# A change to a kernel

A Trainium2 kernel in raw Bass. Each change is traced through the code before it is run; then its result is given, and at the end why.

## The inputs

From the reference program:

~~~python
kernel_name = 'mk_cond_resid_d2_seqx_r2_54c91c'
~~~

The reference program's inputs, by name, type and shape:

~~~text
x: float32 [8, 1024, 512]
itok_B_0_8: int32 [8]
itok_B_0_63: int32 [8]
L0_cond_W1: float32 [10, 512, 128]
L0_cond_b1: float32 [10, 128]
L0_cond_W2: float32 [10, 128, 512]
L0_cond_b2: float32 [10, 512]
L0_cond_gamma: float32 [10, 512]
L0_cond_beta: float32 [10, 512]
L1_cond_W: float32 [64, 512, 512]
L1_cond_b: float32 [64, 512]
~~~

## The kernel

This version passes the check below. Parts that the changes do not touch are left out, as marked.

~~~python
from contextlib import ExitStack
import concourse.bass as bass
from concourse import mybir
P = 128
def cond_resid_kernel(nc, x_rows, x_cols, l0_ids, l1_ids, w1_all, w2_all, b2_all, b1_cols,
                      ln_cols, w_all, b_cols, out_cols):
    f32, f32r, i32 = mybir.dt.float32, mybir.dt.float32r, mybir.dt.int32
    ALU = mybir.AluOpType
    ACT = mybir.ActivationFunctionType
    ds = bass.ds
    SAMPLES = l0_ids.shape[1]
    D = x_rows.shape[1]
    A = w1_all.shape[1]
    KC = D // P
    BLOCK = KC
    NB = BLOCK * P
    TILES = x_rows.shape[0] // P
    PER = TILES // SAMPLES
    BLOCKS = TILES // BLOCK
    assert A == P and NB == 512 and D == 512 and PER == 2 * BLOCK
    EPS = 1e-05
    LOAD_COLS, LOAD_ROWS = 10, 6
    XHI, XLO, UP = 7, 6, 5
    BIAS_ROWS = 3
    DOWN = 0
    NORM = -1
    OUT = -7
    FINISH = -8
    LAST = TILES - 1 - FINISH
    PLAIN_UP, PLAIN_DOWN = 2 * PER, PER
    OPEN = 11
    WARM_UPS = 20
    def there(i):
        return 0 <= i < TILES
    def w_part(s):
        m, part = s // PER, s % PER - (3 if s // PER == 0 else 2)
        return m, part if 0 <= m < SAMPLES and -1 <= part < KC else None
    def turned(s):
        first = {1: s - 5, 2: s - 4}.get(s % BLOCK, -1)
        return (first, first + 1) if there(first) else ()
    with ExitStack() as ctx:
        def sb(name, shape, dt=f32):
            return ctx.enter_context(nc.sbuf_tensor(name, shape, dt))
        def ps(name):
            return ctx.enter_context(nc.psum_tensor(name, [P, 512], f32))
        def sem(name):
            return ctx.enter_context(nc.semaphore(name))
        XC, XR, WR, OS = 16, 8, 8, 4
        xT = sb("xT", [P, XC, NB])
        xrow = sb("xrow", [P, XR, D])
        xT_hi = sb("xT_hi", [P, KC, NB], f32r)
        xT_lo = sb("xT_lo", [P, KC, NB], f32r)
        hT = sb("hT", [P, 2, NB])
        hT_hi = sb("hT_hi", [P, 2, NB], f32r)
        hT_lo = sb("hT_lo", [P, 2, NB], f32r)
        y = sb("y", [P, WR, D])
        x1T_hi = sb("x1T_hi", [P, WR, NB], f32r)
        x1T_lo = sb("x1T_lo", [P, WR, NB], f32r)
        out_sb = sb("out_sb", [P, OS, NB])
        w1 = sb("w1", [P, 2, KC, A])
        w2 = sb("w2", [P, 2, D])
        w = sb("w", [P, KC, D])
        w1_hi = sb("w1_hi", [P, 2, KC, A], f32r)
        w1_lo = sb("w1_lo", [P, 2, KC, A], f32r)
        w2_hi = sb("w2_hi", [P, 2, D], f32r)
        w2_lo = sb("w2_lo", [P, 2, D], f32r)
        w_hi = sb("w_hi", [P, 2, KC, D], f32r)
        w_lo = sb("w_lo", [P, 2, KC, D], f32r)
        b2_rows = sb("b2_rows", [P, 2, D])
        b1 = sb("b1", [P, SAMPLES])
# ... lines 71 to 85 left out
        h_ps = [ps(f"h_ps{k}") for k in range(2)]
        down_ps = [ps(f"down_ps{k}") for k in range(2)]
        turn_ps = [ps(f"turn_ps{k}") for k in range(2)]
# ... lines 89 to 95 left out
        w1_first_in = [sem(f"w1_first_in{k}") for k in range(KC)]
        w1_in = [sem(f"w1_in{k}") for k in range(2)]
# ... lines 98 to 100 left out
        gamma_beta_in = [sem(f"gamma_beta_in{m}") for m in range(SAMPLES)]
        b_in = [sem(f"b_in{m}") for m in range(SAMPLES)]
        up_done, down_done, turn_done, out_done = (sem(n) for n in ("up_done", "down_done", "turn_done", "out_done"))
        xhi_done, xlo_done = sem("xhi_done"), sem("xlo_done")
        relu_done, hhi_done, hlo_done = sem("relu_done"), sem("hhi_done"), sem("hlo_done")
        rowbias_done, y_done = sem("rowbias_done"), sem("y_done")
        stats_done, mean_var_done, std_done, rstd0_done, newton_done, rstd_done, shift_done, norm_done = (
            sem(n) for n in ("stats_done", "mean_var_done", "std_done", "rstd0_done", "newton_done", "rstd_done",
                             "shift_done", "norm_done"))
        merge_done, x1hi_done, x1lo_done, final_done = (
            sem(n) for n in ("merge_done", "x1hi_done", "x1lo_done", "final_done"))
        w1hi_done, w1lo_done, w2hi_done, w2lo_done, diag_done, whi_done, wlo_done = (
            sem(n) for n in ("w1hi_done", "w1lo_done", "w2hi_done", "w2lo_done", "diag_done", "whi_done", "wlo_done"))
        ident_zero, ident_done, eps_done = (sem(n) for n in ("ident_zero", "ident_done", "eps_done"))
        def wait_cols(engine, i):
            if i < KC:
                engine.wait_ge(first_cols_in[i], 16)
            else:
                pair, slots = i // 2, XC // 2
                before = 0 if pair % slots < KC // 2 else 1
                engine.wait_ge(cols_in[pair % slots], 16 * (pair // slots + before))
        block = ctx.enter_context(nc.Block())
        @block.sync
        def _(sp):
            row0 = {0: sp.value_load(l0_ids[0:1, 0:1], min_val=0, max_val=w1_all.shape[0] // D - 1)}
            row1 = {}
            def l0_row(m, rows):
                if m not in row0:
                    if m == 1:
                        sp.wait_ge(ids0_in, 16)
                    row0[m] = sp.value_load(ids0[0:1, m:m + 1], min_val=0, max_val=w1_all.shape[0] // D - 1)
                return sp.snap(row0[m] * rows)
            def l1_row(m, rows):
                if m not in row1:
                    if m == 0:
                        sp.wait_ge(ids1_in, 16)
                    row1[m] = sp.value_load(ids1[0:1, m:m + 1], min_val=0, max_val=w_all.shape[0] // D - 1)
                return sp.snap(row1[m] * rows)
            def load_w1(m):
                row = l0_row(m, D)
                if 2 <= m < 4:
                    sp.wait_ge(up_done, PER * (m - 1))
                if m >= 4:
                    sp.wait_ge(w1lo_done, m - 3)
                sp.dma_start(w1[:, m % 2], w1_all[ds(row, D), :].rearrange("(k p) a -> p k a", p=P)
                             ).then_inc(w1_in[m % 2], 16)
            def load_first_w1(k):
                row = l0_row(0, D)
                sp.dma_start(w1[:, 0, k], w1_all[ds(row + k * P, P), :]).then_inc(w1_first_in[k], 16)
            def load_w2(m):
                row = l0_row(m, A)
                if m == 2:
                    sp.wait_ge(down_done, PER)
                if m >= 3:
                    sp.wait_ge(w2lo_done, m - 2)
                sp.dma_start(w2[:, m % 2], w2_all[ds(row, A), :]).then_inc(w2_in[m % 2], 16)
            def load_w(m):
                row = l1_row(m, D)
                if m >= 1:
                    sp.wait_ge(wlo_done, KC * m)
                sp.dma_start(w[:], w_all[ds(row, D), :].rearrange("(k p) n -> p k n", p=P)).then_inc(w_in, 16)
            def load_b1(m):
                row = l0_row(m, P)
                sp.dma_start(b1[:, m:m + 1], b1_cols[ds(row, P), :]).then_inc(b1_in[m], 16)
            def load_b2(m):
                row = l0_row(m, 1)
                if m >= 2:
                    sp.wait_ge(rowbias_done, PER * (m - 1))
                sp.dma_start(b2_rows[:, m % 2, :], b2_all[ds(row, 1), :].to_broadcast([P, D])
                             ).then_inc(b2_in[m % 2], 16)
            def load_gamma_beta(m):
                row = l0_row(m, P)
                sp.dma_start(gamma_beta[:, m, :], ln_cols[ds(row, P), :]).then_inc(gamma_beta_in[m], 16)
            def load_b(m):
                row = l1_row(m, P)
                sp.dma_start(b[:, m, :], b_cols[ds(row, P), :]).then_inc(b_in[m], 16)
            def load_cols(i):
                m, half, k = i // PER, (i // BLOCK) % 2, i % KC
                if i >= XC:
                    sp.wait_ge(merge_done, i + 2 - XC)
                sp.dma_start(xT[:, i % XC:i % XC + 2, :],
                             x_cols[m * D + k * P:m * D + (k + 2) * P, half * NB:(half + 1) * NB]
                             .rearrange("(c p) n -> p c n", p=P)).then_inc(cols_in[i // 2 % (XC // 2)], 16)
            def load_rows(i):
                if i >= XR:
                    sp.wait_ge(y_done, i + 2 - XR)
                sp.dma_start(xrow[:, i % XR:i % XR + 2, :],
                             x_rows[i * P:(i + 2) * P, :].rearrange("(t p) d -> p t d", p=P)
                             ).then_inc(rows_in[i // 2 % (XR // 2)], 16)
            def store(i):
                m, half, k = i // PER, (i // BLOCK) % 2, i % KC
                sp.wait_ge(final_done, i + 1)
                sp.dma_start(out_cols[m * D + k * P:m * D + (k + 1) * P, half * NB:(half + 1) * NB],
                             out_sb[:, i % OS, :]).then_inc(stored[i % OS], 16)
            def opening():
                load_first_w1(0)
                load_first_w1(1)
                load_b1(0)
                load_b2(0)
                load_first_w1(2)
                load_first_w1(3)
                load_rows(0)
                load_w2(0)
                load_rows(2)
                load_w(0)
                load_cols(4)
                load_w1(1)
                load_cols(6)
                load_w2(1)
                load_cols(8)
                load_rows(4)
                load_b(0)
                load_gamma_beta(0)
                load_cols(10)
                load_rows(6)
                load_cols(12)
                load_b1(1)
                load_w1(2)
                load_b2(1)
                load_cols(14)
                load_rows(8)
                load_gamma_beta(1)
            def step(s):
                if s % 2 == 0 and XC <= s + LOAD_COLS < TILES:
                    load_cols(s + LOAD_COLS)
                if (s + 12) % PER == 0 and 3 <= (s + 12) // PER < SAMPLES:
                    load_w1((s + 12) // PER)
                if (s + 9) % PER == 0 and 2 <= (s + 9) // PER < SAMPLES:
                    load_w2((s + 9) // PER)
                    load_b1((s + 9) // PER)
                if (s + 8) % PER == 0 and 2 <= (s + 8) // PER < SAMPLES:
                    load_b2((s + 8) // PER)
                if (s + 3) % PER == 0 and 2 <= (s + 3) // PER < SAMPLES:
                    load_gamma_beta((s + 3) // PER)
                if s % 2 == 0 and there(s + LOAD_ROWS):
                    load_rows(s + LOAD_ROWS)
                if (s + 1) % PER == 0 and 1 <= (s + 1) // PER < SAMPLES:
                    load_w((s + 1) // PER)
                if s % PER == 2 and PER <= s < TILES:
                    load_b(s // PER)
                if there(s + FINISH):
                    store(s + FINISH)
            opening()
            for s in range(4, LAST + 1):
                step(s)
            for k in range(OS):
                sp.wait_ge(stored[k], 16 * (TILES // OS))
        @block.scalar
        def _(act):
            def load_first_cols(k):
                nc.scalar.dma_start(xT[:, k, :], x_cols[k * P:(k + 1) * P, 0:NB]).then_inc(first_cols_in[k], 16)
            def load_ids():
                nc.scalar.dma_start(ids0[:], l0_ids).then_inc(ids0_in, 16)
                nc.scalar.dma_start(ids1[:], l1_ids).then_inc(ids1_in, 16)
            def load_table():
                act.wait_ge(eps_done, 1)
                nc.scalar.activation(table[:], eps[:], ACT.Sqrt)
            def x_hi(i):
                wait_cols(act, i)
                if i >= PLAIN_UP + KC:
                    act.wait_ge(up_done, i - KC + 1)
                nc.scalar.copy(xT_hi[:, i % KC, :], xT[:, i % XC, :]).then_inc(xhi_done, 1)
            def w1_high(m):
                act.wait_ge(w1_in[m % 2], 16 * ((m + 1) // 2))
                if m >= 4:
                    act.wait_ge(up_done, PER * (m - 1))
                nc.scalar.copy(w1_hi[:, m % 2], w1[:, m % 2]).then_inc(w1hi_done, 1)
            def w2_high(m):
                act.wait_ge(w2_in[m % 2], 16 * (m // 2 + 1))
                if m >= 3:
                    act.wait_ge(down_done, PER * (m - 1))
                nc.scalar.copy(w2_hi[:, m % 2], w2[:, m % 2]).then_inc(w2hi_done, 1)
            def w_high(m, k):
                act.wait_ge(diag_done, m + 1)
                if m >= 2:
                    act.wait_ge(out_done, PER * (m - 1))
                nc.scalar.copy(w_hi[:, m % 2, k], w[:, k]).then_inc(whi_done, 1)
            def relu(blk):
                m = blk // 2
                act.wait_ge(up_done, BLOCK * (blk + 1))
                if blk % 2 == 0:
                    act.wait_ge(b1_in[m], 16)
                if 2 <= blk < 4:
                    act.wait_ge(down_done, BLOCK * (blk - 1))
                if blk >= 4:
                    act.wait_ge(hlo_done, blk - 3)
                nc.scalar.activation(hT[:, blk % 2, :], h_ps[blk % 2][:], ACT.Relu, bias=b1[:, m:m + 1]
                                     ).then_inc(relu_done, 1)
            def h_high(blk):
                act.wait_ge(relu_done, blk + 1)
                if blk >= 4:
                    act.wait_ge(down_done, BLOCK * (blk - 1))
                nc.scalar.copy(hT_hi[:, blk % 2, :], hT[:, blk % 2, :]).then_inc(hhi_done, 1)
            def standard(i):
                r = i % WR
                act.wait_ge(mean_var_done, i + 1)
                nc.scalar.activation(std[:, r:r + 1], mean_var[:, r, 1:2], ACT.Sqrt, bias=eps[:]
                                     ).then_inc(std_done, 1)
            def normalise(i):
                r = slice(i % WR, i % WR + 1)
                act.wait_ge(shift_done, i + 1)
                nc.scalar.activation(y[:, i % WR, :], y[:, i % WR, :], ACT.Identity, bias=shift[:, r],
                                     scale=rstd[:, r]).then_inc(norm_done, 1)
            def x1_high(i):
                beta = KC + i % KC
                act.wait_ge(merge_done, i + 1)
                if i >= WR:
                    act.wait_ge(out_done, BLOCK * (i // BLOCK - 1))
                nc.scalar.activation(x1T_hi[:, i % WR, :], turn_ps[i % 2][:], ACT.Identity,
                                     bias=gamma_beta[:, i // PER, beta:beta + 1]).then_inc(x1hi_done, 1)
            def finish(i):
                act.wait_ge(out_done, i + 1)
                if i % PER == 0:
                    act.wait_ge(b_in[i // PER], 16)
                if i >= OS:
                    act.wait_ge(stored[i % OS], 16 * (i // OS))
                nc.scalar.activation(out_sb[:, i % OS, :], out_ps[i % 2][:], ACT.Identity,
                                     bias=b[:, i // PER, i % KC:i % KC + 1]).then_inc(final_done, 1)
            def opening():
                for k in range(KC):
                    load_first_cols(k)
                load_ids()
                load_table()
                relu(0)
                standard(0)
                standard(1)
                standard(2)
                w_high(0, 0)
                normalise(0)
                w_high(0, 1)
                standard(3)
                w_high(0, 2)
                normalise(1)
                normalise(2)
                w2_high(1)
                normalise(3)
                relu(1)
                x1_high(0)
                x1_high(1)
                w_high(0, 3)
                x1_high(2)
                relu(2)
                x1_high(3)
                standard(4)
                h_high(2)
                w1_high(2)
                standard(5)
                finish(0)
                standard(6)
                normalise(4)
                standard(7)
                normalise(5)
                normalise(6)
                normalise(7)
                finish(1)
                x_hi(16)
                x1_high(4)
                x1_high(5)
                standard(8)
                standard(9)
                x1_high(6)
                x_hi(17)
                w_high(1, 0)
                x1_high(7)
                relu(3)
                finish(2)
                standard(10)
                normalise(8)
                h_high(3)
                normalise(9)
            def step(s):
                for i in turned(s):
                    x1_high(i)
                if there(s + FINISH):
                    finish(s + FINISH)
                if (s + UP) % BLOCK == BLOCK - 1 and there(s + UP):
                    relu((s + UP) // BLOCK)
                if there(s + XHI):
                    x_hi(s + XHI)
                if (s + UP) % BLOCK == BLOCK - 1 and there(s + UP):
                    h_high((s + UP) // BLOCK)
                if there(s + NORM):
                    normalise(s + NORM)
                m, part = s // PER, s % PER
                if part == 0 and m + 1 < SAMPLES:
                    w1_high(m + 1)
                if part == 4 and m + 1 < SAMPLES:
                    w2_high(m + 1)
                m, k = w_part(s)
                if k is not None and k >= 0:
                    w_high(m, k)
                if there(s + DOWN):
                    standard(s + DOWN)
# ... lines 394 to 397 left out
        def _(dve):
            nc.vector.memset(eps[:], EPS).then_inc(eps_done, 1)
            def add_rows(i):
                dve.wait_ge(down_done, i + 1)
                dve.wait_ge(rowbias_done, i + 1)
                if i >= WR:
                    dve.wait_ge(turn_done, BLOCK * (i // BLOCK - 1))
                nc.vector.tensor_tensor(y[:, i % WR, :], down_ps[i % 2][:], xrow[:, i % XR, :], ALU.add
                                        ).then_inc(y_done, 1)
            def statistics(i):
                dve.wait_ge(y_done, i + 1)
                nc.vector.bn_stats(stats[:, i % WR, :], y[:, i % WR, :]).then_inc(stats_done, 1)
            def mean_variance(i):
                dve.wait_ge(stats_done, i + 1)
                nc.vector.bn_aggr(mean_var[:, i % WR, :], stats[:, i % WR, :]).then_inc(mean_var_done, 1)
            def rstd_start(i):
                r = slice(i % WR, i % WR + 1)
                dve.wait_ge(std_done, i + 1)
                nc.vector.tensor_scalar(neg_half_var[:, r], mean_var[:, i % WR, 1:2], -0.5, -0.5 * EPS,
                                        ALU.mult, ALU.add)
                nc.vector.reciprocal(rstd0[:, r], std[:, r]).then_inc(rstd0_done, 1)
            def rstd_newton(i):
                r = slice(i % WR, i % WR + 1)
                dve.wait_ge(rstd0_done, i + 1)
                nc.vector.tensor_scalar(newton[:, r], neg_half_var[:, r], rstd0[:, r], rstd0[:, r],
                                        ALU.mult, ALU.mult).then_inc(newton_done, 1)
            def rstd_end(i):
                r = slice(i % WR, i % WR + 1)
                dve.wait_ge(newton_done, i + 1)
                nc.vector.tensor_scalar(rstd[:, r], newton[:, r], 1.5, rstd0[:, r], ALU.add, ALU.mult
                                        ).then_inc(rstd_done, 1)
            def mean_shift(i):
                r = slice(i % WR, i % WR + 1)
                dve.wait_ge(rstd_done, i + 1)
                nc.vector.tensor_scalar(shift[:, r], mean_var[:, i % WR, 0:1], rstd[:, r], -1.0,
                                        ALU.mult, ALU.mult).then_inc(shift_done, 1)
            def merge(i):
                gamma = i % KC
                dve.wait_ge(turn_done, i + 1)
                if i % PER == 0:
                    dve.wait_ge(gamma_beta_in[i // PER], 16)
                nc.vector.scalar_tensor_tensor(turn_ps[i % 2][:], turn_ps[i % 2][:],
                                               gamma_beta[:, i // PER, gamma:gamma + 1],
                                               xT[:, i % XC, :], ALU.mult, ALU.add).then_inc(merge_done, 1)
            def x1_low(i):
                beta = KC + i % KC
                dve.wait_ge(x1hi_done, i + 1)
                nc.vector.scalar_tensor_tensor(x1T_lo[:, i % WR, :], turn_ps[i % 2][:],
                                               gamma_beta[:, i // PER, beta:beta + 1],
                                               x1T_hi[:, i % WR, :].bitcast(f32),
                                               ALU.add, ALU.subtract).then_inc(x1lo_done, 1)
            def opening():
                add_rows(0)
# ... lines 451 to 535 left out
                mean_shift(9)
                mean_variance(10)
                x1_low(7)
            def step(s):
                tiles = turned(s)
                if tiles:
                    for i in tiles:
                        merge(i)
                    if there(s + NORM):
                        rstd_start(s + NORM)
                        rstd_newton(s + NORM)
                    if there(s + DOWN):
                        add_rows(s + DOWN)
                    if there(s + NORM):
                        rstd_end(s + NORM)
                    for i in tiles:
                        x1_low(i)
                    if there(s + NORM):
                        mean_shift(s + NORM)
                    if there(s + DOWN):
                        statistics(s + DOWN)
                    if there(s + DOWN):
                        mean_variance(s + DOWN)
                    return
                if there(s + DOWN) and s % BLOCK != 0:
                    add_rows(s + DOWN)
                if there(s + NORM):
                    rstd_start(s + NORM)
                    rstd_newton(s + NORM)
                if there(s + NORM):
                    rstd_end(s + NORM)
                    mean_shift(s + NORM)
                if there(s + DOWN) and s % BLOCK == 0:
                    add_rows(s + DOWN)
                if there(s + DOWN):
                    statistics(s + DOWN)
                    mean_variance(s + DOWN)
            opening()
            for s in range(OPEN, LAST + 1):
                step(s)
        @block.gpsimd
        def _(pool):
            nc.gpsimd.memset(ident[:], 0.0).then_inc(ident_zero, 1)
            pool.wait_ge(ident_zero, 1)
            nc.gpsimd.affine_select(out=ident[:], in_=ident[:], compare_op=ALU.not_equal, fill=1.0, base=0,
                                    pattern=[[-1, P]], channel_multiplier=1).then_inc(ident_done, 1)
            def bias_rows(i):
                m = i // PER
                pool.wait_ge(rows_in[i // 2 % (XR // 2)], 16 * (i // XR + 1))
                if i % PER == 0:
                    pool.wait_ge(b2_in[m % 2], 16 * (m // 2 + 1))
                nc.gpsimd.tensor_tensor(xrow[:, i % XR, :], xrow[:, i % XR, :], b2_rows[:, m % 2, :],
                                        ALU.add).then_inc(rowbias_done, 1)
            def x_lo(i):
                pool.wait_ge(xhi_done, i - PLAIN_UP + 1)
                nc.gpsimd.tensor_tensor(xT_lo[:, i % KC, :], xT[:, i % XC, :],
                                        xT_hi[:, i % KC, :].bitcast(f32), ALU.subtract).then_inc(xlo_done, 1)
            def h_low(blk):
                pool.wait_ge(hhi_done, blk - 1)
                nc.gpsimd.tensor_tensor(hT_lo[:, blk % 2, :], hT[:, blk % 2, :],
                                        hT_hi[:, blk % 2, :].bitcast(f32), ALU.subtract).then_inc(hlo_done, 1)
            def w1_low(m):
                pool.wait_ge(w1hi_done, m - 1)
                nc.gpsimd.tensor_tensor(w1_lo[:, m % 2], w1[:, m % 2], w1_hi[:, m % 2].bitcast(f32),
                                        ALU.subtract).then_inc(w1lo_done, 1)
            def w2_low(m):
                pool.wait_ge(w2hi_done, m)
                nc.gpsimd.tensor_tensor(w2_lo[:, m % 2], w2[:, m % 2], w2_hi[:, m % 2].bitcast(f32),
                                        ALU.subtract).then_inc(w2lo_done, 1)
            def w_diagonal(m):
                pool.wait_ge(w_in, 16 * (m + 1))
                diagonal = w[:].rearrange("p k (j c) -> p (k j) c", c=P)[:, 0:KC * KC:KC + 1, :]
                nc.gpsimd.tensor_tensor(diagonal, diagonal, ident[:].unsqueeze(1).to_broadcast([P, KC, P]),
                                        ALU.add).then_inc(diag_done, 1)
            def w_low(m, k):
                pool.wait_ge(whi_done, KC * m + k + 1)
                nc.gpsimd.tensor_tensor(w_lo[:, m % 2, k], w[:, k], w_hi[:, m % 2, k].bitcast(f32),
                                        ALU.subtract).then_inc(wlo_done, 1)
            def opening():
                bias_rows(0)
                bias_rows(1)
                bias_rows(2)
                bias_rows(3)
                w_diagonal(0)
                w_low(0, 0)
                w_low(0, 1)
                w_low(0, 2)
                bias_rows(4)
                bias_rows(5)
                bias_rows(6)
                w_low(0, 3)
                bias_rows(7)
                h_low(2)
                w2_low(1)
                bias_rows(8)
                w1_low(2)
                bias_rows(9)
                bias_rows(10)
                bias_rows(11)
                x_lo(16)
                w_diagonal(1)
                bias_rows(12)
                x_lo(17)
                bias_rows(13)
                h_low(3)
                w_low(1, 0)
            def step(s):
                if OPEN + XLO < s + XLO < TILES:
                    x_lo(s + XLO)
                if there(s + BIAS_ROWS):
                    bias_rows(s + BIAS_ROWS)
                if (s + UP) % BLOCK == BLOCK - 1 and there(s + UP):
                    h_low((s + UP) // BLOCK)
                m, part = s // PER, s % PER
                if part == 0 and m + 1 < SAMPLES:
                    w1_low(m + 1)
                if part == 4 and m + 1 < SAMPLES:
                    w2_low(m + 1)
                m, k = w_part(s)
                if k == -1:
                    w_diagonal(m)
                elif k is not None:
                    w_low(m, k)
            pool.wait_ge(ident_done, 1)
            opening()
            for s in range(OPEN, TILES):
                step(s)
        @block.tensor
        def _(pe):
            def product(out, terms, first=True, last=True):
                for n, (lhsT, rhs) in enumerate(terms):
                    mm = nc.tensor.matmul(out, lhsT, rhs, start=first and n == 0,
                                          stop=last and n == len(terms) - 1)
                return mm
            def up(i):
                k, blk, m = i % KC, i // BLOCK, i // PER
                if i < PLAIN_UP:
                    wait_cols(pe, i)
                    if i < KC:
                        pe.wait_ge(w1_first_in[k], 16)
                    if i == PER:
                        pe.wait_ge(w1_in[1], 16)
                else:
                    pe.wait_ge(xlo_done, i - PLAIN_UP + 1)
                    if i % PER == 0:
                        pe.wait_ge(w1lo_done, m - 1)
                if k == 0 and blk >= 2:
                    pe.wait_ge(relu_done, blk - 1)
                if i < PLAIN_UP:
                    terms = [(w1[:, m, k], xT[:, i % XC, :])]
                else:
                    hi, lo = w1_hi[:, m % 2, k], w1_lo[:, m % 2, k]
                    terms = [(hi, xT_hi[:, k]), (lo, xT_hi[:, k]), (hi, xT_lo[:, k])]
                product(h_ps[blk % 2][:], terms, first=k == 0, last=k == KC - 1).then_inc(up_done, 1)
            def down(i):
                blk, m = i // BLOCK, i // PER
                rows = slice((i % BLOCK) * P, (i % BLOCK + 1) * P)
                if i < PLAIN_DOWN:
                    if i % BLOCK == 0:
                        pe.wait_ge(relu_done, blk + 1)
                    if i == 0:
                        pe.wait_ge(w2_in[0], 16)
                else:
                    if i % BLOCK == 0:
                        pe.wait_ge(hlo_done, blk - 1)
                    if i % PER == 0:
                        pe.wait_ge(w2lo_done, m)
                if i >= 2:
                    pe.wait_ge(y_done, i - 1)
                if i < PLAIN_DOWN:
                    terms = [(hT[:, blk % 2, rows], w2[:, 0, :])]
                else:
                    hi, lo = hT_hi[:, blk % 2, rows], hT_lo[:, blk % 2, rows]
                    terms = [(hi, w2_hi[:, m % 2]), (hi, w2_lo[:, m % 2]), (lo, w2_hi[:, m % 2])]
                product(down_ps[i % 2][:], terms).then_inc(down_done, 1)
            def turn(i):
                k, blk = i % KC, i // BLOCK
                if k == 0:
                    pe.wait_ge(norm_done, BLOCK * (blk + 1))
                if i >= 2 and i % 2 == 0:
                    pe.wait_ge(x1lo_done, i)
                for t in range(BLOCK):
                    mm = nc.tensor.transpose(turn_ps[i % 2][:, t * P:(t + 1) * P],
                                             y[:, (blk * BLOCK + t) % WR, k * P:(k + 1) * P], ident[:])
                mm.then_inc(turn_done, 1)
            def out(i):
                j, blk, m = i % KC, i // BLOCK, i // PER
                if i % PER == 0:
                    pe.wait_ge(wlo_done, KC * (m + 1))
                if j == 0:
                    pe.wait_ge(x1lo_done, BLOCK * (blk + 1))
                if i >= 2:
                    pe.wait_ge(final_done, i - 1)
                cols = slice(j * P, (j + 1) * P)
                terms = []
                for k in range(KC):
                    hi, lo = w_hi[:, m % 2, k, cols], w_lo[:, m % 2, k, cols]
                    x1 = (blk * BLOCK + k) % WR
                    terms += [(hi, x1T_hi[:, x1]), (lo, x1T_hi[:, x1]), (hi, x1T_lo[:, x1])]
                product(out_ps[i % 2][:], terms).then_inc(out_done, 1)
            def opening():
                for i in range(BLOCK):
                    up(i)
                down(0)
                down(1)
                down(2)
                down(3)
                up(4)
                up(5)
                up(6)
                up(7)
                up(8)
                up(9)
                turn(0)
                turn(1)
                down(4)
                down(5)
                up(10)
                down(6)
                turn(2)
                turn(3)
                up(11)
                up(12)
                up(13)
                down(7)
                out(0)
                down(8)
                up(14)
                down(9)
                out(1)
                turn(4)
                turn(5)
                up(15)
                out(2)
                turn(6)
                turn(7)
                down(10)
                out(3)
            def step(s):
                for i in turned(s):
                    turn(i)
                if there(s + DOWN):
                    down(s + DOWN)
                if there(s + UP):
                    up(s + UP)
                if there(s + OUT):
                    out(s + OUT)
            pe.wait_ge(ident_done, 1)
            for _ in range(WARM_UPS):
                nc.tensor.matmul(turn_ps[0][:, :P], ident[:], ident[:], start=True, stop=True)
# ... lines 786 to 788 left out
def kernel(x, itok_B_0_8, itok_B_0_63, L0_cond_W1, L0_cond_b1, L0_cond_W2, L0_cond_b2, L0_cond_gamma,
# ... lines 790 to 794 left out
    S, R, D = x.shape
    def columns(a):
        a = np.asarray(a)
        return a.reshape(a.shape[0], -1, P).transpose(0, 2, 1).reshape(a.shape[0] * P, -1)
    arrays = {
        "x_rows": x.reshape(S * R, D),
        "x_cols": x.transpose(0, 2, 1).reshape(S * D, R),
        "l0_ids": np.asarray(itok_B_0_8).reshape(1, S),
        "l1_ids": np.asarray(itok_B_0_63).reshape(1, S),
# ... lines 804 to 813 left out
    args = [nc.dram_tensor(n, a.shape, mybir.dt.from_np(a.dtype), kind="ExternalInput").ap()
            for n, a in arrays.items()]
    out = nc.dram_tensor("out_cols", (S * D, R), mybir.dt.float32, kind="ExternalOutput").ap()
# ... lines 817 to 821 left out
~~~

## The check

Each version is built for the chip and then run in the instruction-level simulator with its race detector on. The run must end, and the outputs must be finite and agree with the reference within bounds. A version can fail by a data race, a semaphore race, a deadlock, NaN or inf, wrong values, a read of memory that it has not written, or a refusal by the build. The simulator fills memory that was never written with NaN and refuses most reads of bytes that still belong to an earlier tile.

## Change 1, to the kernel above

~~~diff
--- before.py
+++ after.py
@@ -19,15 +19,16 @@
     BLOCKS = TILES // BLOCK
     assert A == P and NB == 512 and D == 512 and PER == 2 * BLOCK
     EPS = 1e-05
-    LOAD_COLS, LOAD_ROWS = 10, 6
-    XHI, XLO, UP = 7, 6, 5
+    LOAD_COLS, LOAD_ROWS = 8, 6
+    UP = 5
     BIAS_ROWS = 3
     DOWN = 0
     NORM = -1
-    OUT = -7
-    FINISH = -8
-    LAST = TILES - 1 - FINISH
-    PLAIN_UP, PLAIN_DOWN = 2 * PER, PER
+    OUT = -9
+    LAST = TILES - OUT
+    PLAIN_DOWN = PER
+    SQUARED = 2 * BLOCK
+    Q = 32
     OPEN = 11
     WARM_UPS = 20
     def there(i):
@@ -35,9 +36,15 @@
     def w_part(s):
         m, part = s // PER, s % PER - (3 if s // PER == 0 else 2)
         return m, part if 0 <= m < SAMPLES and -1 <= part < KC else None
-    def turned(s):
-        first = {1: s - 5, 2: s - 4}.get(s % BLOCK, -1)
-        return (first, first + 1) if there(first) else ()
+    def merged(s):
+        first = {3: s - 7, 0: s - 6}.get(s % BLOCK, -1)
+        return (first, first + 1) if first >= SQUARED and there(first) else ()
+    def out_of(s):
+        i = {10: 3, 11: 4, 12: 5, 13: -1, 14: 6, 15: -1, 16: 7}.get(s, s + OUT)
+        return i if there(i) else None
+    def moved(s):
+        blk = (s - 5) // BLOCK
+        return blk if s % BLOCK == 1 and SQUARED <= blk * BLOCK < TILES else None
     with ExitStack() as ctx:
         def sb(name, shape, dt=f32):
             return ctx.enter_context(nc.sbuf_tensor(name, shape, dt))
@@ -48,20 +55,18 @@
         XC, XR, WR, OS = 16, 8, 8, 4
         xT = sb("xT", [P, XC, NB])
         xrow = sb("xrow", [P, XR, D])
-        xT_hi = sb("xT_hi", [P, KC, NB], f32r)
-        xT_lo = sb("xT_lo", [P, KC, NB], f32r)
         hT = sb("hT", [P, 2, NB])
         hT_hi = sb("hT_hi", [P, 2, NB], f32r)
         hT_lo = sb("hT_lo", [P, 2, NB], f32r)
         y = sb("y", [P, WR, D])
+        squares = sb("squares", [P, 2, D // Q, P])
+        normT = sb("normT", [P, KC, NB])
         x1T_hi = sb("x1T_hi", [P, WR, NB], f32r)
         x1T_lo = sb("x1T_lo", [P, WR, NB], f32r)
         out_sb = sb("out_sb", [P, OS, NB])
         w1 = sb("w1", [P, 2, KC, A])
         w2 = sb("w2", [P, 2, D])
         w = sb("w", [P, KC, D])
-        w1_hi = sb("w1_hi", [P, 2, KC, A], f32r)
-        w1_lo = sb("w1_lo", [P, 2, KC, A], f32r)
         w2_hi = sb("w2_hi", [P, 2, D], f32r)
         w2_lo = sb("w2_lo", [P, 2, D], f32r)
         w_hi = sb("w_hi", [P, 2, KC, D], f32r)
@@ -101,7 +106,8 @@
         gamma_beta_in = [sem(f"gamma_beta_in{m}") for m in range(SAMPLES)]
         b_in = [sem(f"b_in{m}") for m in range(SAMPLES)]
         up_done, down_done, turn_done, out_done = (sem(n) for n in ("up_done", "down_done", "turn_done", "out_done"))
-        xhi_done, xlo_done = sem("xhi_done"), sem("xlo_done")
+        square_done = sem("square_done")
+        moved_in = [sem(f"moved_in{q}") for q in range(KC)]
         relu_done, hhi_done, hlo_done = sem("relu_done"), sem("hhi_done"), sem("hlo_done")
         rowbias_done, y_done = sem("rowbias_done"), sem("y_done")
         stats_done, mean_var_done, std_done, rstd0_done, newton_done, rstd_done, shift_done, norm_done = (
@@ -109,8 +115,8 @@
                              "shift_done", "norm_done"))
         merge_done, x1hi_done, x1lo_done, final_done = (
             sem(n) for n in ("merge_done", "x1hi_done", "x1lo_done", "final_done"))
-        w1hi_done, w1lo_done, w2hi_done, w2lo_done, diag_done, whi_done, wlo_done = (
-            sem(n) for n in ("w1hi_done", "w1lo_done", "w2hi_done", "w2lo_done", "diag_done", "whi_done", "wlo_done"))
+        w2hi_done, w2lo_done, diag_done, whi_done, wlo_done = (
+            sem(n) for n in ("w2hi_done", "w2lo_done", "diag_done", "whi_done", "wlo_done"))
         ident_zero, ident_done, eps_done = (sem(n) for n in ("ident_zero", "ident_done", "eps_done"))
         def wait_cols(engine, i):
             if i < KC:
@@ -138,10 +144,8 @@
                 return sp.snap(row1[m] * rows)
             def load_w1(m):
                 row = l0_row(m, D)
-                if 2 <= m < 4:
+                if m >= 2:
                     sp.wait_ge(up_done, PER * (m - 1))
-                if m >= 4:
-                    sp.wait_ge(w1lo_done, m - 3)
                 sp.dma_start(w1[:, m % 2], w1_all[ds(row, D), :].rearrange("(k p) a -> p k a", p=P)
                              ).then_inc(w1_in[m % 2], 16)
             def load_first_w1(k):
@@ -192,6 +196,13 @@
                 sp.wait_ge(final_done, i + 1)
                 sp.dma_start(out_cols[m * D + k * P:m * D + (k + 1) * P, half * NB:(half + 1) * NB],
                              out_sb[:, i % OS, :]).then_inc(stored[i % OS], 16)
+            def move(blk):
+                sp.wait_ge(square_done, BLOCK * (blk + 1) - SQUARED)
+                sp.wait_ge(merge_done, BLOCK * blk)
+                for q in range(KC):
+                    for j in range(KC):
+                        source = squares[Q * q:Q * (q + 1), blk % 2].rearrange("a (k j) r -> a k j r", j=KC)[:, :, j, :]
+                        sp.dma_start(normT[Q * j:Q * (j + 1), :, q * P:(q + 1) * P], source).then_inc(moved_in[q], 16)
             def opening():
                 load_first_w1(0)
                 load_first_w1(1)
@@ -221,6 +232,8 @@
                 load_rows(8)
                 load_gamma_beta(1)
             def step(s):
+                if moved(s) is not None:
+                    move(moved(s))
                 if s % 2 == 0 and XC <= s + LOAD_COLS < TILES:
                     load_cols(s + LOAD_COLS)
                 if (s + 12) % PER == 0 and 3 <= (s + 12) // PER < SAMPLES:
@@ -238,8 +251,8 @@
                     load_w((s + 1) // PER)
                 if s % PER == 2 and PER <= s < TILES:
                     load_b(s // PER)
-                if there(s + FINISH):
-                    store(s + FINISH)
+                if s >= 8 and out_of(s - 1) is not None:
+                    store(out_of(s - 1))
             opening()
             for s in range(4, LAST + 1):
                 step(s)
@@ -255,16 +268,6 @@
             def load_table():
                 act.wait_ge(eps_done, 1)
                 nc.scalar.activation(table[:], eps[:], ACT.Sqrt)
-            def x_hi(i):
-                wait_cols(act, i)
-                if i >= PLAIN_UP + KC:
-                    act.wait_ge(up_done, i - KC + 1)
-                nc.scalar.copy(xT_hi[:, i % KC, :], xT[:, i % XC, :]).then_inc(xhi_done, 1)
-            def w1_high(m):
-                act.wait_ge(w1_in[m % 2], 16 * ((m + 1) // 2))
-                if m >= 4:
-                    act.wait_ge(up_done, PER * (m - 1))
-                nc.scalar.copy(w1_hi[:, m % 2], w1[:, m % 2]).then_inc(w1hi_done, 1)
             def w2_high(m):
                 act.wait_ge(w2_in[m % 2], 16 * (m // 2 + 1))
                 if m >= 3:
@@ -284,8 +287,11 @@
                     act.wait_ge(down_done, BLOCK * (blk - 1))
                 if blk >= 4:
                     act.wait_ge(hlo_done, blk - 3)
-                nc.scalar.activation(hT[:, blk % 2, :], h_ps[blk % 2][:], ACT.Relu, bias=b1[:, m:m + 1]
-                                     ).then_inc(relu_done, 1)
+                by_tile, by_column = hT[:, blk % 2, :], h_ps[blk % 2][:]
+                if blk * BLOCK >= SQUARED:
+                    by_tile = by_tile.rearrange("a (t q r) -> a q t r", t=BLOCK, q=KC)
+                    by_column = by_column.rearrange("a (q t r) -> a q t r", q=KC, t=BLOCK)
+                nc.scalar.activation(by_tile, by_column, ACT.Relu, bias=b1[:, m:m + 1]).then_inc(relu_done, 1)
             def h_high(blk):
                 act.wait_ge(relu_done, blk + 1)
                 if blk >= 4:
@@ -343,7 +349,6 @@
                 x1_high(3)
                 standard(4)
                 h_high(2)
-                w1_high(2)
                 standard(5)
                 finish(0)
                 standard(6)
@@ -353,13 +358,11 @@
                 normalise(6)
                 normalise(7)
                 finish(1)
-                x_hi(16)
                 x1_high(4)
                 x1_high(5)
                 standard(8)
                 standard(9)
                 x1_high(6)
-                x_hi(17)
                 w_high(1, 0)
                 x1_high(7)
                 relu(3)
@@ -369,21 +372,17 @@
                 h_high(3)
                 normalise(9)
             def step(s):
-                for i in turned(s):
-                    x1_high(i)
-                if there(s + FINISH):
-                    finish(s + FINISH)
+                if out_of(s - 1) is not None:
+                    finish(out_of(s - 1))
+                if there(s + NORM):
+                    normalise(s + NORM)
                 if (s + UP) % BLOCK == BLOCK - 1 and there(s + UP):
                     relu((s + UP) // BLOCK)
-                if there(s + XHI):
-                    x_hi(s + XHI)
+                for i in merged(s):
+                    x1_high(i)
                 if (s + UP) % BLOCK == BLOCK - 1 and there(s + UP):
                     h_high((s + UP) // BLOCK)
-                if there(s + NORM):
-                    normalise(s + NORM)
                 m, part = s // PER, s % PER
-                if part == 0 and m + 1 < SAMPLES:
-                    w1_high(m + 1)
                 if part == 4 and m + 1 < SAMPLES:
                     w2_high(m + 1)
                 m, k = w_part(s)
@@ -400,8 +399,10 @@
             def add_rows(i):
                 dve.wait_ge(down_done, i + 1)
                 dve.wait_ge(rowbias_done, i + 1)
-                if i >= WR:
+                if WR <= i < WR + SQUARED:
                     dve.wait_ge(turn_done, BLOCK * (i // BLOCK - 1))
+                if i >= WR + SQUARED:
+                    dve.wait_ge(square_done, i - WR - SQUARED + 1)
                 nc.vector.tensor_tensor(y[:, i % WR, :], down_ps[i % 2][:], xrow[:, i % XR, :], ALU.add
                                         ).then_inc(y_done, 1)
             def statistics(i):
@@ -431,12 +432,23 @@
                 dve.wait_ge(rstd_done, i + 1)
                 nc.vector.tensor_scalar(shift[:, r], mean_var[:, i % WR, 0:1], rstd[:, r], -1.0,
                                         ALU.mult, ALU.mult).then_inc(shift_done, 1)
+            def square(i):
+                blk, t = i // BLOCK, i % BLOCK
+                dve.wait_ge(norm_done, i + 1)
+                nc.vector.transpose(squares[:, blk % 2, :, t * Q:(t + 1) * Q], y[:, i % WR, :]).then_inc(square_done, 1)
             def merge(i):
-                gamma = i % KC
-                dve.wait_ge(turn_done, i + 1)
+                gamma, blk = i % KC, i // BLOCK
+                if i < SQUARED:
+                    dve.wait_ge(turn_done, i + 1)
+                else:
+                    dve.wait_ge(x1lo_done, i - 1)
+                    if i % BLOCK == 0:
+                        for q in range(KC):
+                            dve.wait_ge(moved_in[q], 16 * KC * (blk + 1 - SQUARED // BLOCK))
                 if i % PER == 0:
                     dve.wait_ge(gamma_beta_in[i // PER], 16)
-                nc.vector.scalar_tensor_tensor(turn_ps[i % 2][:], turn_ps[i % 2][:],
+                normed = turn_ps[i % 2][:] if i < SQUARED else normT[:, i % KC, :]
+                nc.vector.scalar_tensor_tensor(turn_ps[i % 2][:], normed,
                                                gamma_beta[:, i // PER, gamma:gamma + 1],
                                                xT[:, i % XC, :], ALU.mult, ALU.add).then_inc(merge_done, 1)
             def x1_low(i):
@@ -536,40 +548,26 @@
                 mean_shift(9)
                 mean_variance(10)
                 x1_low(7)
+                square(8)
+                square(9)
             def step(s):
-                tiles = turned(s)
-                if tiles:
-                    for i in tiles:
-                        merge(i)
-                    if there(s + NORM):
-                        rstd_start(s + NORM)
-                        rstd_newton(s + NORM)
-                    if there(s + DOWN):
-                        add_rows(s + DOWN)
-                    if there(s + NORM):
-                        rstd_end(s + NORM)
-                    for i in tiles:
-                        x1_low(i)
-                    if there(s + NORM):
-                        mean_shift(s + NORM)
-                    if there(s + DOWN):
-                        statistics(s + DOWN)
-                    if there(s + DOWN):
-                        mean_variance(s + DOWN)
-                    return
-                if there(s + DOWN) and s % BLOCK != 0:
-                    add_rows(s + DOWN)
                 if there(s + NORM):
                     rstd_start(s + NORM)
                     rstd_newton(s + NORM)
+                if there(s + DOWN):
+                    add_rows(s + DOWN)
                 if there(s + NORM):
                     rstd_end(s + NORM)
                     mean_shift(s + NORM)
-                if there(s + DOWN) and s % BLOCK == 0:
-                    add_rows(s + DOWN)
+                for i in merged(s):
+                    merge(i)
                 if there(s + DOWN):
                     statistics(s + DOWN)
                     mean_variance(s + DOWN)
+                for i in merged(s):
+                    x1_low(i)
+                if there(s + NORM):
+                    square(s + NORM)
             opening()
             for s in range(OPEN, LAST + 1):
                 step(s)
@@ -586,18 +584,10 @@
                     pool.wait_ge(b2_in[m % 2], 16 * (m // 2 + 1))
                 nc.gpsimd.tensor_tensor(xrow[:, i % XR, :], xrow[:, i % XR, :], b2_rows[:, m % 2, :],
                                         ALU.add).then_inc(rowbias_done, 1)
-            def x_lo(i):
-                pool.wait_ge(xhi_done, i - PLAIN_UP + 1)
-                nc.gpsimd.tensor_tensor(xT_lo[:, i % KC, :], xT[:, i % XC, :],
-                                        xT_hi[:, i % KC, :].bitcast(f32), ALU.subtract).then_inc(xlo_done, 1)
             def h_low(blk):
                 pool.wait_ge(hhi_done, blk - 1)
                 nc.gpsimd.tensor_tensor(hT_lo[:, blk % 2, :], hT[:, blk % 2, :],
                                         hT_hi[:, blk % 2, :].bitcast(f32), ALU.subtract).then_inc(hlo_done, 1)
-            def w1_low(m):
-                pool.wait_ge(w1hi_done, m - 1)
-                nc.gpsimd.tensor_tensor(w1_lo[:, m % 2], w1[:, m % 2], w1_hi[:, m % 2].bitcast(f32),
-                                        ALU.subtract).then_inc(w1lo_done, 1)
             def w2_low(m):
                 pool.wait_ge(w2hi_done, m)
                 nc.gpsimd.tensor_tensor(w2_lo[:, m % 2], w2[:, m % 2], w2_hi[:, m % 2].bitcast(f32),
@@ -628,27 +618,20 @@
                 h_low(2)
                 w2_low(1)
                 bias_rows(8)
-                w1_low(2)
                 bias_rows(9)
                 bias_rows(10)
                 bias_rows(11)
-                x_lo(16)
                 w_diagonal(1)
                 bias_rows(12)
-                x_lo(17)
                 bias_rows(13)
                 h_low(3)
                 w_low(1, 0)
             def step(s):
-                if OPEN + XLO < s + XLO < TILES:
-                    x_lo(s + XLO)
                 if there(s + BIAS_ROWS):
                     bias_rows(s + BIAS_ROWS)
                 if (s + UP) % BLOCK == BLOCK - 1 and there(s + UP):
                     h_low((s + UP) // BLOCK)
                 m, part = s // PER, s % PER
-                if part == 0 and m + 1 < SAMPLES:
-                    w1_low(m + 1)
                 if part == 4 and m + 1 < SAMPLES:
                     w2_low(m + 1)
                 m, k = w_part(s)
@@ -669,24 +652,15 @@
                 return mm
             def up(i):
                 k, blk, m = i % KC, i // BLOCK, i // PER
-                if i < PLAIN_UP:
-                    wait_cols(pe, i)
-                    if i < KC:
-                        pe.wait_ge(w1_first_in[k], 16)
-                    if i == PER:
-                        pe.wait_ge(w1_in[1], 16)
-                else:
-                    pe.wait_ge(xlo_done, i - PLAIN_UP + 1)
-                    if i % PER == 0:
-                        pe.wait_ge(w1lo_done, m - 1)
+                wait_cols(pe, i)
+                if i < KC:
+                    pe.wait_ge(w1_first_in[k], 16)
+                if i % PER == 0 and m >= 1:
+                    pe.wait_ge(w1_in[m % 2], 16 * ((m + 1) // 2))
                 if k == 0 and blk >= 2:
                     pe.wait_ge(relu_done, blk - 1)
-                if i < PLAIN_UP:
-                    terms = [(w1[:, m, k], xT[:, i % XC, :])]
-                else:
-                    hi, lo = w1_hi[:, m % 2, k], w1_lo[:, m % 2, k]
-                    terms = [(hi, xT_hi[:, k]), (lo, xT_hi[:, k]), (hi, xT_lo[:, k])]
-                product(h_ps[blk % 2][:], terms, first=k == 0, last=k == KC - 1).then_inc(up_done, 1)
+                product(h_ps[blk % 2][:], [(w1[:, m % 2, k], xT[:, i % XC, :])], first=k == 0, last=k == KC - 1
+                        ).then_inc(up_done, 1)
             def down(i):
                 blk, m = i // BLOCK, i // PER
                 rows = slice((i % BLOCK) * P, (i % BLOCK + 1) * P)
@@ -772,14 +746,12 @@
                 down(10)
                 out(3)
             def step(s):
-                for i in turned(s):
-                    turn(i)
                 if there(s + DOWN):
                     down(s + DOWN)
                 if there(s + UP):
                     up(s + UP)
-                if there(s + OUT):
-                    out(s + OUT)
+                if out_of(s) is not None:
+                    out(out_of(s))
             pe.wait_ge(ident_done, 1)
             for _ in range(WARM_UPS):
                 nc.tensor.matmul(turn_ps[0][:, :P], ident[:], ident[:], start=True, stop=True)
@@ -796,8 +768,9 @@
     def columns(a):
         a = np.asarray(a)
         return a.reshape(a.shape[0], -1, P).transpose(0, 2, 1).reshape(a.shape[0] * P, -1)
+    by_square = x.reshape(S * R // 512, 4, 4, 32, D).transpose(0, 2, 1, 3, 4).reshape(S * R, D)
     arrays = {
-        "x_rows": x.reshape(S * R, D),
+        "x_rows": np.concatenate([x.reshape(S * R, D)[:2 * 512], by_square[2 * 512:]]),
         "x_cols": x.transpose(0, 2, 1).reshape(S * D, R),
         "l0_ids": np.asarray(itok_B_0_8).reshape(1, S),
         "l1_ids": np.asarray(itok_B_0_63).reshape(1, S),
~~~

### Trace

1. The hunks, in order.
- Constants: `LOAD_COLS` 10→8, `OUT` −9, `LAST = TILES + 9`, `SQUARED = 8`, `Q = 32`.
- `turned` gives way to `merged`, `out_of`, `moved`.
- SBUF: `xT_hi/lo`, `w1_hi/lo` go; `squares` [128, 2, 16, 128] and `normT` [128, 4, 512] come.
- Semaphores: `square_done`, `moved_in[0..3]` come; `xhi/xlo/w1hi/w1lo_done` go.
- `load_w1` waits on `up_done` only.
- `move`: 16 SBUF→SBUF DMAs, `squares`→`normT`; SP `step` and `store` retimed.
- ACT: `x_hi`, `w1_high` go; `relu` permutes `hT` from block 2; `step` reordered.
- DVE: `add_rows` waits, new `square`, `merge` reads `normT`, new `step`.
- Pool: `x_lo`, `w1_low` go.
- PE: `up` is plain; `turn` only in the opening.
- Host: `x_rows` permuted from row 1024.

2. Space. Removed per partition: 8+8+4+4 = 24 KiB. Added: 16+8 = 24 KiB. Semaphores: net +1. No refusal on space.

3. Schedule numbers. `merged`: s=15→(8,9), 16→(10,11), 19→(12,13), 20→(14,15); s=11, 12 give first 4, 6, below 8, so empty. `moved`: s=13→block 2, 17→block 3. `out_of`: 10→3, 11→4, 12→5, 14→6, 16→7, 17→8, onward s−9. PE issues out(4) at s=11; ACT finish(3) at s=11 follows finish(2) of the opening. SP at s=8, 9, 10 stores `out_of(7)` (−2, none), `out_of(8)` (−1, none), `out_of(9)`=0. Is a store skipped? s=11 gives `out_of(10)`=3. Tiles 1 and 2 would need `out_of` = 1, 2, that is s=10 and 11 under s−9, and the table maps those to 3 and 4.

4. Checking step 3 by listing SP's stores in full. s=8: −2, None. s=9: −1, None. s=10: store(0). s=11: store(3). s=12: store(4). s=13: store(5). s=14: None. s=15: store(6). s=16: None. s=17: store(7). s=18: store(8). The SP `opening` has no `store` call. The old line `if there(s + FINISH): store(s + FINISH)` covered every tile; the new one never issues store(1) or store(2).

5. Consequence on `stored`. store increments `stored[i % OS]` by 16. finish(i) has `act.wait_ge(stored[i % OS], 16 * (i // OS))` for i ≥ 4. finish(4) needs `stored[0]` ≥ 16, given by store(0) at s=10. finish(5) needs `stored[1]` ≥ 16. The only remaining increments of `stored[1]` come from store(5), store(9), …; store(5) begins with `sp.wait_ge(final_done, 6)`, and the sixth increment of `final_done` is finish(5) itself. ACT at s=13 (`out_of(12)`=5) stands on `stored[1]`=0 and SP at s=13 stands on `final_done`=5 at most. Neither can move, on any schedule. finish(6) and `stored[2]` have the same cycle behind it, and the closing `stored[k] ≥ 16 * (TILES // OS)` could not be met for k=1, 2.

6. Does something come earlier: a refusal at build? `nc.vector.transpose` writes a [128, 16, 32] strided view from a [128, 512] input. The Trainium skill, "VectorE: DVE Perf Modes", states that the DVE transposes 32×32 blocks SBUF to SBUF, which fits both operands; on differing operand shapes the Trainium skill does not say, so this stays open. The `move` source is [32, 4, 128] on partitions 32q.., destination [32, 4, 128] on partitions 32j..; partitions come from dim 0 on both sides, the last dim is a 512-byte run, dtypes equal, increments 16. `relu` views are four-dimensional, fp32, PSUM in and SBUF out. `merge` now reads two SBUF tensors and a pointer scalar, all from partition 0, and writes fp32 to PSUM from DVE: legal.

7. An earlier hang on SP? s=4: load_rows(10) waits `y_done` ≥ 4. s=6: load_rows(12), `y_done` ≥ 6. s=7: load_w2(2) waits `down_done` ≥ 8, load_w(1) waits `wlo_done` ≥ 4. s=8: load_cols(16) waits `merge_done` ≥ 2. s=10: load_cols(18) needs 4; s=12: load_w1(3) needs `up_done` ≥ 16, load_cols(20) needs `merge_done` ≥ 6. All come from the openings; the DVE opening is partly left out, so only its printed end, x1_low(7), supports the merges up to 7. PE up(16) at s=11 waits for pair 8: slot 0, `before` 0, `cols_in[0]` ≥ 16, from load_cols(16) at SP s=8, and `w1_in[0]` ≥ 16 from load_w1(2). Those are met before the cycle of step 5.

8. Races before the stall. load_cols(16) overwrites `xT` slots 0, 1, read by up(0), up(1) and merge(0), merge(1); `merge_done` ≥ 2 follows turn, which follows those `up` matmuls through relu, down and normalise. With `xlo_done` gone, later tiles rely on `merge_done` too, from tile 8 on with square and move in place of turn in the chain. load_w1(2) in the opening waits `up_done` ≥ 8, closing the reads of `w1[:, 0]`. square(8), square(9) wait `norm_done` ≥ 9, 10, from normalise(8), normalise(9) in the ACT opening. add_rows(11..15) wait `turn_done` ≥ 4 or 8, given by turn(0..7). No unordered pair shows here.

9. `move(2)` at SP s=13 comes ahead of store(5): it waits `square_done` ≥ 4 and `merge_done` ≥ 8. square(10) is at DVE s=11, square(11) at s=12, needing normalise(11) at ACT s=12, which follows finish(4) and precedes finish(5). So move(2) runs. It reads `squares[:, 0]`, columns t·32 for t=0..3, all four written by square(8..11); `normT` has no earlier reader. Four DMAs share each `moved_in[q]`, and merge(8) waits for the full 16·4·1 = 64. The Trainium skill, "DMA: Bandwidth & Descriptors", warns that partial counts on a shared semaphore prove nothing; 64 is the whole count, and move(3) is held by `merge_done` ≥ 12.

10. Past the stall. normalise(12) sits after finish(5) in ACT s=13, so square(12) at DVE s=13 blocks, and merge(8) at s=15 is never reached. The PSUM reuse in merge(8) and merge(9) (`x1lo_done` ≥ i−1, against x1_high and x1_low of tile i−2) and the reuse of `squares` by block 4 therefore never execute. The layout is consistent on paper: tile t row (q, r) is token q·128+t·32+r in `by_square`, in the `relu` views and in `normT[.., q*P + t*Q + r]`, but no output check is reached.

11. Weighing. The cycle finish(5) → `stored[1]` → store(5) → `final_done` ≥ 6 → finish(5) rests on printed lines only and holds on every schedule once tile 5 exists, which the hand-written openings up to tile 15 ensure. A refusal of the transpose operands at build would come first but is only possible. The missing output tiles 1 and 2 would show as NaN only if the run ended. The forecast is a deadlock at ACT and SP step 13.

Verdict before the run: it deadlocks (chance of passing: 2 in 100).

### Result

The version deadlocked.

~~~text
DeadlockException: Deadlock detected!
simulate(): machine quiescent with 26 timeline(s) still parked — deadlock:
  core 0 I-1176: parked on SemWait { wait: SyncWait { sync_type: semaphore, id: 117, ant_name: Some("stored1"), wait_mode: sem_ge_imm, wait_value: Some(16), wait_reg: None }, receive_overhead_ns: 8 }
  core 0 I-2165: parked on SemWait { wait: SyncWait { sync_type: semaphore, id: 178, ant_name: Some("norm_done"), wait_mode: sem_ge_imm, wait_value: Some(13), wait_reg: None }, receive_overhead_ns: 7 }
  core 0 I-299: parked on SemWait { wait: SyncWait { sync_type: semaphore, id: 182, ant_name: Some("final_done"), wait_mode: sem_ge_imm, wait_value: Some(6), wait_reg: None }, receive_overhead_ns: 0 }
[cut]
~~~

## Trying a fix

Step 5 found this cycle: I-1176 is `finish(5)` parked on `stored1` at 16, and I-299 is SP's `store(5)` on `final_done` at 6. I-2165, `norm_done` at 13, is `square(12)` behind it, as in step 10. Step 4 lists the stores omitted by `out_of`.

~~~diff
--- before.py
+++ after.py
@@ -41,5 +41,5 @@
         return (first, first + 1) if first >= SQUARED and there(first) else ()
     def out_of(s):
-        i = {10: 3, 11: 4, 12: 5, 13: -1, 14: 6, 15: -1, 16: 7}.get(s, s + OUT)
+        i = {7: 0, 8: 1, 9: 2, 10: 3, 11: 4, 12: 5, 13: -1, 14: 6, 15: -1, 16: 7}.get(s, s + OUT)
         return i if there(i) else None
     def moved(s):
~~~

SP now stores tiles 0, 1, 2, 3 at s=8 to 11, then every later tile once, so `finish(5)` and `finish(6)` get their counts and the closing waits can be met. PE and ACT steps start at `OPEN`, so the new keys leave their printed schedules alone. The added waits need only `finish(0)` to `finish(2)` of the opening. What remains is code the stall hid: `move(3)`, merges from `normT`, and the permuted layout, which recount cleanly. Chance of passing: 90 in 100.

The patched version passed the check.

The run confirms that the three added keys remove the stall and that the outputs agree with the reference; the patched version was not run on a chip. The patch cures the fault and gives up no part of the change. Separate calls `store(1)` and `store(2)` in SP's `step`, each made once, at s=9 and s=10, so ahead of `store(5)` and `store(6)` respectively, should also do; that was not run. The forecast's "PE and ACT steps start at `OPEN`" is a guess, likely right: those loop lines are left out.

## Why change 1 failed

The rule comes from the code's own counts: a wait that guards an `out_sb` slot can be met only if SP issues every earlier store on that slot. Before the change, `store(s + FINISH)` with `FINISH = -8` issued tiles 0, 1 and 2 at s=8, 9 and 10. A chip would hang too (not run), since the Trainium skill, "Debugging Trainium Hangs", names unsatisfiable semaphore waits as a cause.

The trace in hindsight. Steps 4 and 5 decided it: listing SP's stores exposed the gap, and the cycle of step 5 is the one in the message. Step 10 predicted the stall of `square(12)`. Step 7 rested in part on the left-out DVE opening. Step 11 overstates when it says that the cycle "rests on printed lines only": the loop that calls ACT's `step` is left out, and it is the message's `stored1` wait that shows `finish(5)` was reached. The patched version's pass settles step 6, since the build accepted the transpose operands, and it covers in the simulator the `turn_ps`, `squares` and layout points of step 10.

To carry over. When a change replaces an offset such as `s + FINISH` with a lookup shared by several engines, list the tiles each engine's loop issues from its own first step, since SP's loop starts at 4 with no stores in its opening. Check that every tile appears once and that each slot semaphore can reach its count.
